# A change to a kernel

A Trainium2 kernel in Tile for eight cores. Each change is traced through the code before it is run; then its result is given, and at the end why.

## The inputs

From the reference program:

~~~python
kernel_name = 'mk_prb_d2_jaxref_r8_00fd4c'
~~~

The reference program's inputs, by name, type and shape, before any split over the cores:

~~~text
L0_attn_query: bfloat16 [2, 512, 256]
L0_attn_w_q: bfloat16 [256, 2048]
L0_attn_b_q: bfloat16 [2048]
L0_attn_w_k: bfloat16 [256, 2048]
L0_attn_b_k: bfloat16 [2048]
L0_attn_w_v: bfloat16 [256, 2048]
L0_attn_b_v: bfloat16 [2048]
L0_attn_w_o: bfloat16 [2048, 256]
L0_attn_b_o: bfloat16 [256]
L0_ffn_sim_matrix: bfloat16 [256, 32]
L0_ffn_gates: bfloat16 [32]
L0_ffn_w_q: bfloat16 [32, 64, 256]
L0_ffn_w_k: bfloat16 [32, 64, 256]
L0_ffn_w_v: bfloat16 [32, 64, 256]
L0_ffn_o_weights: bfloat16 [32, 64, 256]
L1_attn_Wq: bfloat16 [256, 256]
L1_attn_bq: bfloat16 [256]
L1_attn_Wk: bfloat16 [256, 256]
L1_attn_bk: bfloat16 [256]
L1_attn_Wv: bfloat16 [256, 256]
L1_attn_bv: bfloat16 [256]
L1_attn_Wo: bfloat16 [256, 256]
L1_attn_bo: bfloat16 [256]
L1_ffn_gate_weight: bfloat16 [8, 256]
L1_ffn_gate_up_proj: bfloat16 [8, 1024, 256]
L1_ffn_down_proj: bfloat16 [8, 256, 512]
~~~

## The kernel

This version passes the check below. Parts that the changes do not touch are left out, as marked.

~~~python
import math
from contextlib import ExitStack
import ml_dtypes
import numpy as np
import concourse.bass as bass
import concourse.tile as tile
from concourse import mybir
from concourse.libnrt import (
    PhysicalAddress,
    get_dma_mask_from_physical,
    logical_to_physical_core_id,
)
BF = mybir.dt.bfloat16
F32 = mybir.dt.float32
U32 = mybir.dt.uint32
POOL = mybir.EngineType.Pool
ALU = mybir.AluOpType
ACTF = mybir.ActivationFunctionType
AX = mybir.AxisListType
NEG = -1e30
C8 = ("core_a", "core_b", "hbm")
C4 = ("core_b", "hbm")
# ... lines 23 to 35 left out
def _peers(arm):
    base = arm.logical - arm.logical % 8
    res = []
    for r in range(8):
        ph = logical_to_physical_core_id(base + r, arm.node_id_4)
        res.append((PhysicalAddress.from_phys(ph), get_dma_mask_from_physical(arm.pa.phys, ph)))
    return res
def _pick(masks, per):
    taken = 0
    res = [0] * len(masks)
    for k in sorted(range(len(masks)), key=lambda i: bin(masks[i]).count("1")):
        free = [e for e in range(16) if (masks[k] >> e) & 1 and not (taken >> e) & 1][:per]
        assert len(free) == per, (masks, per)
        res[k] = sum(1 << e for e in free)
        taken |= res[k]
    return res
def _consts():
# ... lines 53 to 63 left out
    iota8 = np.tile(np.arange(8, dtype=np.float32)[None, :], (128, 1))
# ... lines 65 to 73 left out
    for _ in range(3):
# ... lines 75 to 92 left out
def kernel(tc, ins, outs):
    nc = tc.nc
    PE, ACT, DVE, GP, SP = nc.tensor, nc.scalar, nc.vector, nc.gpsimd, nc.sync
    ET = mybir.EngineType
    I = ins
# ... lines 98 to 105 left out
    with (
        tc.sbuf_pool(name="sb", bufs=1) as sb,
        tc.sbuf_pool(name="wk", bufs=3) as wk,
        tc.psum_pool(name="psA", bufs=3) as psA,
        tc.psum_pool(name="psB", bufs=2) as psB,
        tc.psum_pool(name="psC", bufs=3) as psC,
        tc.manual_schedule(engines={ET.PE, ET.Activation, ET.DVE, ET.Pool, ET.SP}),
    ):
        def T(shape, dt, name):
            return sb.tile(shape, dt, name=name)
        def two(shape, dt, name):
            return [T(shape, dt, name + "ab"[k]) for k in range(2)]
        recv1 = two([128, 2, 256], BF, "recv1")
        XT = two([128, 8, 2, 64], BF, "XT")
# ... lines 120 to 140 left out
        simb = T([128, 2, 32], BF, "simb")
# ... lines 142 to 147 left out
        fv = T([128, 16, 256], BF, "fv")
        SP.dma_start(out=fv[:], in_=I["L0_ffn_w_v"].rearrange("e (s h) c -> (e s) h c", s=4))
        fo = T([128, 16, 256], BF, "fo")
# ... lines 151 to 176 left out
        qkv = qk_d[:, 0, :].rearrange("p (g n c) -> p g n c", g=4, n=4)
# ... lines 178 to 182 left out
        jdv = DVE.partition_id() % 4
# ... lines 184 to 209 left out
        xnT = T([128, 2, 512], BF, "xnT")
        def ln0_stats(hf):
            for t in (2 * hf, 2 * hf + 1):
                st = wk.tile([128, 6], F32, name="bnst")
                DVE.bn_stats(out=st[:], in_=xt[:, t, :])
                DVE.bn_aggr(out=mv0[:, t, :], in_=st[:])
            ve = T([128, 2], F32, "ve0%d" % hf)
            DVE.tensor_scalar(out=ve[:], in0=mv0[:, 2 * hf:2 * hf + 2, 1], scalar1=1e-5, scalar2=None, op0=ALU.add)
            GP.tensor_tensor(out=rs0[:, 2 * hf:2 * hf + 2], in0=ve[:], in1=mh[:], op=ALU.pow)
        def ln0_norm(hf):
            for t in (2 * hf, 2 * hf + 1):
                DVE.tensor_scalar(out=xnb[:, t, :], in0=xt[:, t, :], scalar1=mv0[:, t, 0:1], scalar2=rs0[:, t:t + 1], op0=ALU.subtract, op1=ALU.mult)
        def ln0_T(hf):
            pt = psB.tile([128, 2, 256], BF, name="tpb", tag="b")
            for a in range(2):
                for t in range(2):
                    PE.transpose(pt[:, a, t * 128:(t + 1) * 128], xnb[:, 2 * hf + t, a * 128:(a + 1) * 128], ident)
            DVE.tensor_copy(out=xnT[:, :, 256 * hf:256 * hf + 256], in_=pt[:])
        bT = T([128, 12], F32, "bT")
        bqs = T([128, 4], F32, "bqs")
        def bias0():
            pb = psC.tile([128, 12], BF, name="pbias", tag="c")
            PE.transpose(pb[:], brow[:], ident[0:12, 0:12])
            DVE.tensor_copy(out=bT[:], in_=pb[:])
            DVE.tensor_scalar(out=bqs[:], in0=bT[:, 0:4], scalar1=SC0, scalar2=None, op0=ALU.mult)
        qT = T([128, 4, 512], BF, "qT")
        kT = T([128, 4, 512], BF, "kT")
        vv = T([128, 4, 4, 129], BF, "vv")
        GP.memset(vv[:, :, :, 128:129], 1.0)
        def qk_proj(h, hf):
            c0 = 256 * hf
            pq = psA.tile([128, 512], F32, name="pq", tag="a")
            for k, nm in enumerate("qk"):
                for a in range(2):
                    PE.matmul(pq[:, 256 * k:256 * k + 256], lhsT=wsb[nm][:, a, h * 128:(h + 1) * 128], rhs=xnT[:, a, c0:c0 + 256], start=a == 0, stop=a == 1)
            ACT.activation(out=qT[:, h, c0:c0 + 256], in_=pq[:, 0:256], func=ACTF.Identity, bias=bqs[:, h:h + 1], scale=SC0)
            ACT.activation(out=kT[:, h, c0:c0 + 256], in_=pq[:, 256:512], func=ACTF.Identity, bias=bT[:, 4 + h:5 + h])
        def v_proj(t):
            pv = psA.tile([128, 512], F32, name="pv", tag="a")
            for a in range(2):
                PE.matmul(pv[:], lhsT=xnT[:, a, t * 128:(t + 1) * 128], rhs=wsb["v"][:, a, :], start=a == 0, stop=a == 1)
            dst, src = vv[:, t, :, 0:128], pv[:].rearrange("p (h d) -> p h d", h=4)
            if t % 2:
                ACT.copy(out=dst, in_=src)
            else:
                DVE.tensor_copy(out=dst, in_=src)
        OT = two([128, 4, 256], BF, "OT")
        class Unit:
            def mx(self):
                self.nm = wk.tile([128, 1], F32, name="nm", bufs=6)
                DVE.tensor_reduce(out=self.nm[:], in_=self.S[:, 0:self.N], axis=AX.X, op=ALU.max, negate=True)
            def e(self):
                N = self.N
                self.P = wk.tile([128, 512], BF, name="P", bufs=5)
                ACT.activation(out=self.P[:, 0:N], in_=self.S[:, 0:N], func=ACTF.Exp, bias=self.nm[:])
            def t1(self):
                N, pp, eng = self.N, self.pp, self.ev
                self.PT = wk.tile([128, 512], BF, name="PT", bufs=4)
                if eng:
                    ACT.copy(out=self.PT[:, 0:N], in_=pp[:, 0:N])
                else:
                    DVE.tensor_copy(out=self.PT[:, 0:N], in_=pp[:, 0:N])
        pos = {}
        class U0(Unit):
            ev = 0
            def __init__(self, h, n):
                self.h, self.n, self.N = h, n, 128 * (n + 1)
            def s(self):
                h, n, N = self.h, self.n, self.N
                self.S = psA.tile([128, 512], F32, name="S", tag="a")
                PE.matmul(self.S[:, 0:N], lhsT=qT[:, h, n * 128:(n + 1) * 128], rhs=kT[:, h, 0:N], start=True, stop=True)
                PE.matmul(self.S[:, N - 128:N], lhsT=ident, rhs=maskd, start=False, stop=True, skip_group_check=True)
            def t0(self):
                pp = psB.tile([128, 512], BF, name="pp", tag="b")
                for kb in range(self.n + 1):
                    PE.transpose(pp[:, kb * 128:(kb + 1) * 128], self.P[:, kb * 128:(kb + 1) * 128], ident)
                self.pp = pp
            def p(self):
                h, n = self.h, self.n
                n2 = n % 2
                if n2 == 0:
                    pos[0] = psC.tile([128, 2, 129], F32, name="po", tag="c")
# ... lines 292 to 294 left out
                if n2:
                    rr = wk.tile([128, 2], F32, name="rr")
                    DVE.reciprocal(out=rr[:], in_=po[:, :, 128])
                    self.O = wk.tile([128, 2, 128], BF, name="On", bufs=3)
                    for k in range(2):
                        ACT.activation(out=self.O[:, k, :], in_=po[:, k, 0:128], func=ACTF.Copy, scale=rr[:, k:k + 1])
            def q(self):
                h, n = self.h, self.n
                if n % 2:
                    pt = psB.tile([128, 2, 128], BF, name="pot", tag="b")
                    for k in range(2):
                        PE.transpose(pt[:, k, :], self.O[:, k, :], ident)
                    dst = OT[n // 2][:, h, :].rearrange("p (j n i) -> p n j i", n=2, j=4)
                    src = pt[:].rearrange("p n (j i) -> p n j i", j=4)
                    if h % 2:
                        ACT.activation(out=dst, in_=src, func=ACTF.Identity, bias=bT[:, 8 + h:9 + h])
                    else:
                        DVE.tensor_scalar(out=dst, in0=src, scalar1=bT[:, 8 + h:9 + h], scalar2=None, op0=ALU.add)
        wvd = T([128, 2, 64], BF, "wvd")
        wodT = T([128, 2, 64], BF, "wodT")
        wod = T([64, 256], BF, "wod")
        cT = T([64, 128], BF, "cT")
        def gating():
            rsp = T([128, 4, 2], BF, "rsp")
            DVE.tensor_copy(out=rsp[:, :, 0], in_=rs0[:])
            DVE.tensor_tensor(out=rsp[:, :, 1], in0=rs0[:], in1=rsp[:, :, 0], op=ALU.subtract)
            mr = T([128, 4], F32, "mr")
            DVE.tensor_tensor(out=mr[:], in0=rs0[:], in1=mv0[:, :, 0], op=ALU.mult)
            mrp = T([128, 4, 2], BF, "mrp")
            DVE.tensor_copy(out=mrp[:, :, 0], in_=mr[:])
            DVE.tensor_tensor(out=mrp[:, :, 1], in0=mr[:], in1=mrp[:, :, 0], op=ALU.subtract)
            ps = psC.tile([128, 3, 2], F32, name="psr", tag="c")
            for a in range(2):
                for t in range(4):
                    PE.matmul(ps[:, a, :], lhsT=xt[:, t, a * 128:(a + 1) * 128], rhs=rsp[:, t, :], start=t == 0, stop=t == 3)
            for t in range(4):
                PE.matmul(ps[:, 2, :], lhsT=onesb[:], rhs=mrp[:, t, :], start=t == 0, stop=t == 3)
            yield
            sm = T([128, 2, 33], F32, "sm")
            simf = T([128, 2, 32], F32, "simf")
            GP.tensor_copy(out=simf[:], in_=simb[:])
            DVE.tensor_tensor(out=sm[:, :, 0:32], in0=simb[:], in1=simb[:], op=ALU.mult)
            s3 = T([128, 3], F32, "s3")
            DVE.tensor_reduce(out=s3[:], in_=ps[:], axis=AX.X, op=ALU.add)
            sr = T([128, 2], F32, "sr")
            DVE.tensor_scalar(out=sr[:], in0=s3[:, 0:2], scalar1=s3[:, 2:3], scalar2=None, op0=ALU.subtract)
            DVE.tensor_tensor(out=sm[:, :, 32], in0=sr[:], in1=sr[:], op=ALU.mult)
            srb = T([128, 2, 128], F32, "srb")
            for a in range(2):
                DVE.tensor_scalar(out=srb[:, a, :], in0=onesf[:], scalar1=sr[:, a:a + 1], scalar2=None, op0=ALU.mult)
            pn = psC.tile([128, 72], F32, name="pn", tag="c")
            for a in range(2):
                PE.matmul(pn[0:33, 64:65], lhsT=sm[:, a, :], rhs=onesf[:, 0:1], start=a == 0, stop=a == 1)
            for a in range(2):
                PE.matmul(pn[:, 0:32], lhsT=srb[:, a, :], rhs=simf[:, a, :], start=a == 0, stop=a == 1)
            yield
            nrm = T([33, 1], F32, "nrm")
# ... lines 352 to 354 left out
            rn = T([33, 1], F32, "rn")
            GP.tensor_tensor(out=rn[:], in0=nrm[:], in1=mh[0:33, 0:1], op=ALU.pow)
            yield
            th = T([128, 32], F32, "th")
            ACT.activation(out=th[:], in_=gatb[:], func=ACTF.Tanh, scale=0.5)
            dg = T([33, 33], F32, "dg")
            DVE.tensor_scalar(out=dg[:], in0=id33, scalar1=rn[:], scalar2=None, op0=ALU.mult)
            pr = psC.tile([128, 33], F32, name="prn", tag="c")
            PE.matmul(pr[:], lhsT=onesf[0:33, :], rhs=dg[:], start=True, stop=True)
            yield
            DVE.tensor_scalar(out=th[:], in0=th[:], scalar1=0.5, scalar2=0.5, op0=ALU.mult, op1=ALU.add)
            rnb = T([128, 33], F32, "rnb")
            DVE.tensor_copy(out=rnb[:], in_=pr[:])
# ... lines 368 to 371 left out
            nM = T([128, 1], F32, "nM")
            DVE.tensor_reduce(out=nM[:], in_=gr[:], axis=AX.X, op=ALU.max, negate=True)
            mk = T([128, 32], F32, "mk")
            DVE.tensor_scalar(out=mk[:], in0=lg[:], scalar1=0.0, scalar2=None, op0=ALU.is_gt)
            er = T([128, 32], F32, "er")
            ACT.activation(out=er[:], in_=gr[:], func=ACTF.Exp, bias=nM[:])
            yield
            act = T([128, 1], F32, "act")
            DVE.tensor_reduce(out=act[:], in_=mk[:], axis=AX.X, op=ALU.max)
            ina = T([128, 1], F32, "ina")
            DVE.tensor_scalar(out=ina[:], in0=act[:], scalar1=-1.0, scalar2=1.0, op0=ALU.mult, op1=ALU.add)
# ... lines 383 to 388 left out
            ce = T([128, 32], F32, "ce")
            DVE.scalar_tensor_tensor(out=ce[:], in0=lg[:], scalar=lc[:], in1=tri, op0=ALU.is_equal, op1=ALU.mult)
            DVE.tensor_tensor(out=cg[:], in0=cg[:], in1=ce[:], op=ALU.add)
            gc = T([128, 1], F32, "gc")
            DVE.tensor_scalar(out=gc[:], in0=lc[:], scalar1=0.0, scalar2=None, op0=ALU.max)
            ec = T([128, 1], F32, "ec")
            ACT.activation(out=ec[:], in_=gc[:], func=ACTF.Exp, bias=nM[:])
            yield
            rank = T([128, 1], F32, "rank")
            DVE.tensor_reduce(out=rank[:], in_=cg[:], axis=AX.X, op=ALU.add)
            fb = T([128, 1], F32, "fb")
            DVE.scalar_tensor_tensor(out=fb[:], in0=rank[:], scalar=16.0, in1=ina[:], op0=ALU.is_lt, op1=ALU.mult)
# ... lines 401 to 406 left out
            DVE.reciprocal(out=dn[:], in_=dn[:])
            DVE.scalar_tensor_tensor(out=ec[:], in0=ec[:], scalar=mc[:], in1=dn[:], op0=ALU.mult, op1=ALU.mult)
            R = T([128, 4], BF, "R")
            DVE.tensor_scalar(out=R[:], in0=rm, scalar1=ec[:], scalar2=None, op0=ALU.mult)
            yield
            for src, dst in ((fv, wvd), (fo, wodT)):
                pw = psC.tile([128, 2, 16, 4], F32, name="pw", tag="c")
                for a in range(2):
                    for h in range(16):
                        PE.matmul(pw[:, a, h, :], lhsT=src[:, h, a * 128:(a + 1) * 128], rhs=R[:], start=True, stop=True)
                DVE.tensor_copy(out=dst[:].rearrange("p a f -> p (a f)"), in_=pw[:].rearrange("p a h s -> p (a h s)"))
                yield
            pz = psC.tile([64, 256], BF, name="pz", tag="c")
            for a in range(2):
                PE.transpose(pz[:, a * 128:(a + 1) * 128], wodT[:, a, :], ident)
            DVE.tensor_copy(out=wod[:], in_=pz[:])
            xoT = T([128, 2, 4, 32], BF, "xoT")
            for a in range(2):
                DVE.tensor_copy(
                    out=xoT[:, a, :, :],
                    in_=xnT[:, a, :].rearrange("p (n j i) -> p n j i", n=4, j=4)[:, :, bass.ds(jdv, 1), :].rearrange("p n o i -> p n (o i)"),
                )
            pc = psC.tile([64, 128], F32, name="pc", tag="c")
            for a in range(2):
                PE.matmul(pc[:], lhsT=wvd[:, a, :], rhs=xoT[:, a, :, :].rearrange("p n i -> p (n i)"), start=a == 0, stop=a == 1)
            DVE.tensor_copy(out=cT[:], in_=pc[:])
            yield
        guT = T([128, 2, 1024], BF, "guT")
        dpT = T([128, 4, 256], BF, "dpT")
        gwT = T([128, 2, 8], BF, "gwT")
        bT1 = T([64, 12], F32, "bT1")
        def ffn_prep():
            pgw = psC.tile([128, 32], BF, name="pgw", tag="c")
            for a in range(2):
                PE.transpose(pgw[:, 8 * a:8 * a + 8], gw[:, a * 128:(a + 1) * 128], ident[0:8, 0:8])
            PE.transpose(pgw[0:64, 16:28], brow1[:], ident[0:12, 0:12])
            DVE.tensor_copy(out=gwT[:].rearrange("p a e -> p (a e)"), in_=pgw[:, 0:16])
            DVE.tensor_copy(out=bT1[:], in_=pgw[0:64, 16:28])
            yield
            for a in range(2):
                for hh in range(2):
                    pt = psC.tile([128, 512], BF, name="ptw", tag="c")
                    for t in range(4):
                        PE.transpose(pt[:, t * 128:(t + 1) * 128], gu[:, 4 * hh + t, a * 128:(a + 1) * 128], ident)
                    DVE.tensor_copy(out=guT[:, a, 512 * hh:512 * hh + 512], in_=pt[:])
                    yield
            for t2 in range(2):
                pt = psC.tile([128, 2, 256], BF, name="ptw", tag="c")
                for t in range(2):
                    for a in range(2):
                        PE.transpose(pt[:, t, a * 128:(a + 1) * 128], dpw[:, a, (2 * t2 + t) * 128:(2 * t2 + t + 1) * 128], ident)
                ACT.activation(out=dpT[:, 2 * t2:2 * t2 + 2, :], in_=pt[:], func=ACTF.Copy, scale=0.5)
                yield
        part = two([128, 2, 256], BF, "part")
        xT1 = two([128, 2, 64], BF, "xT1")
# ... lines 462 to 466 left out
        fin = two([64, 256], BF, "fin")
# ... lines 468 to 471 left out
        stack = ExitStack()
        def open_collective():
            nonlocal cc, s1, s2, skv, s3, s4
            GP.memset(recv4[0][:], 0)
            GP.memset(recv4[1][:], 0)
            cc = stack.enter_context(tc.collective(
                replica_groups=[list(range(8))],
                shared_outs=[t[:] for t in (*recv1, *XT, *recvK, *recvV, *recv3, *recv4)],
                sems=10,
            ))
            s1, s2, skv, s3, s4 = (cc.sems[2 * k:2 * k + 2] for k in range(5))
        def arms():
            for arm in tc.SwitchCoreId([POOL], n=256):
                yield arm.logical % 8, _peers(arm)
        def xfer(peer, mask, sem, pieces):
            d = lambda ap: bass.Dst(ap, rid=peer.rid, pnc=peer.pnc, write_sem=sem.sem)
            if len(pieces) == 1:
                return bass.RemoteDMATransfer(dma_engine_mask=mask, srcs=[pieces[0][0]], dsts=[d(pieces[0][1])], alu_op=0)
            return bass.RemoteDMATransfer(dma_engine_mask=mask, pieces=[([s], [d(t)]) for s, t in pieces], alu_op=0)
        def out_proj(hf):
            pp = psC.tile([128, 2, 256], F32, name="ppart", tag="c")
            for jp in range(2):
                for h in range(4):
                    PE.matmul(pp[:, jp, :], lhsT=OT[hf][:, h, jp * 128:(jp + 1) * 128], rhs=wo[:, h, :], start=h == 0, stop=h == 3)
            ACT.copy(out=part[hf][:], in_=pp[:])
            for me, pr in arms():
                b, m = me - me % 4, me % 4
                ms = _pick([pr[b + k][1] for k in range(4)], 4)
                cc.remote_dma_fused([
                    xfer(pr[b + k][0], ms[k], s1[hf],
                         [(part[hf][64 * (k % 2):64 * (k % 2) + 64, k // 2, :], recv1[hf][64 * (m % 2):64 * (m % 2) + 64, m // 2, :])])
                    for k in range(4)])
            cc.wait_inc(s1[hf], 16, acquire=[recv1[hf][:]])
        def token_chain(hf):
            px = psC.tile([64, 256], F32, name="px", tag="c")
            PE.matmul(px[:], lhsT=onesb[0:1, 0:64], rhs=bo[:, 0, :], start=True, stop=False)
            PE.matmul(px[:], lhsT=cT[:, 64 * hf:64 * hf + 64], rhs=wod[:], start=False, stop=False)
            for r in range(2):
                PE.matmul(px[:], lhsT=id2, rhs=recv1[hf][:, r, :], start=False, stop=r == 1)
            DVE.tensor_tensor(out=x1[hf][:], in0=px[:], in1=xo[hf][:], op=ALU.add)
            st = wk.tile([64, 6], F32, name="bnst1")
            DVE.bn_stats(out=st[:], in_=x1[hf][:])
            mv = T([64, 2], F32, "mv1%d" % hf)
            DVE.bn_aggr(out=mv[:], in_=st[:])
            ve = T([64, 1], F32, "ve1%d" % hf)
            DVE.tensor_scalar(out=ve[:], in0=mv[:, 1:2], scalar1=1e-5, scalar2=None, op0=ALU.add)
            rs = T([64, 1], F32, "rs1%d" % hf)
            GP.tensor_tensor(out=rs[:], in0=ve[:], in1=mh[0:64, 0:1], op=ALU.pow)
            yield
            xh = wk.tile([64, 256], BF, name="xh", bufs=2)
            DVE.tensor_scalar(out=xh[:], in0=x1[hf][:], scalar1=mv[:, 0:1], scalar2=rs[:], op0=ALU.subtract, op1=ALU.mult)
            pt = psC.tile([128, 2, 64], BF, name="pt1", tag="c")
            for a in range(2):
                PE.transpose(pt[:, a, :], xh[:, a * 128:(a + 1) * 128], ident[0:64, 0:64])
            DVE.tensor_copy(out=xT1[hf][:], in_=pt[:])
            xTd = wk.tile([128, 2, 2, 64], BF, name="xTd", bufs=2)
            ACT.copy(out=xTd[:], in_=pt[:].unsqueeze(2).to_broadcast([128, 2, 2, 64]))
            for me, pr in arms():
                ms = _pick([pr[k][1] for k in range(8)], 2)
                cc.remote_dma_fused([xfer(pr[k][0], ms[k], s2[hf], [(xT1[hf][:], XT[hf][:, me, :, :])]) for k in range(8)])
            cc.wait_inc(s2[hf], 16, acquire=[XT[hf][:]])
            pk = psC.tile([128, 4, 64], F32, name="pk1", tag="c")
            for g in range(4):
                for a in range(2):
                    PE.matmul(pk[:, g, :], lhsT=w1k[:, a, g * 64:g * 64 + 128], rhs=xT1[hf][:, a, :], start=a == 0, stop=a == 1)
            pv = psC.tile([64, 256], F32, name="pv1", tag="c")
            for a in range(2):
                PE.matmul(pv[:], lhsT=xT1[hf][:, a, :], rhs=w1v[:, a, :], start=a == 0, stop=a == 1)
            ACT.copy(out=V1[hf][:, :, 0:64], in_=pv[:].rearrange("p (g d) -> p g d", g=4))
            DVE.tensor_tensor(
                out=K1[hf][:], in0=pk[0:64, :, :], in1=bT1[:, 4:8].unsqueeze(2).to_broadcast([64, 4, 64]), op=ALU.add)
            for me, pr in arms():
                b, m = me - me % 4, me % 4
# ... lines 545 to 549 left out
                    for k in range(4)])
            cc.wait_inc(skv[hf], 16, acquire=[recvK[hf][:], recvV[hf][:]])
            yield
            pq = psC.tile([128, 4, 64], F32, name="pq1", tag="c")
            for g in range(4):
                for a in range(2):
                    PE.matmul(pq[:, g, :], lhsT=w1q[:, a, g * 64:g * 64 + 128], rhs=xT1[hf][:, a, :], start=a == 0, stop=a == 1)
            Q1 = wk.tile([64, 4, 64], BF, name="Q1", bufs=2)
            DVE.tensor_tensor(out=Q1[:], in0=pq[0:64, :, :], in1=bT1[:, 0:4].unsqueeze(2).to_broadcast([64, 4, 64]), op=ALU.add)
            for g in range(4):
                (DVE if g < 2 else GP).tensor_tensor(
                    out=Qz[hf][0:64, g, :].rearrange("p (n h i) -> p n h i", n=2, h=4),
                    in0=Q1[:, g, :].rearrange("p (n i) -> p n i", n=2).unsqueeze(2).to_broadcast([64, 2, 4, 32]),
                    in1=blk4.unsqueeze(1).unsqueeze(3).to_broadcast([64, 2, 4, 32]), op=ALU.mult)
            xf = wk.tile([64, 256], F32, name="xf", bufs=2)
            GP.tensor_scalar(out=xf[:], in0=x1[hf][:], scalar1=mv[:, 0:1], scalar2=rs[:], op0=ALU.subtract, op1=ALU.mult)
            xl = wk.tile([64, 256], BF, name="xl", bufs=2)
            GP.tensor_tensor(out=xl[:], in0=xf[:], in1=xh[:], op=ALU.subtract)
            yield
            yield
            pt2 = psC.tile([128, 2, 64], BF, name="pt2", tag="c")
            for a in range(2):
                PE.transpose(pt2[:, a, :], xl[:, a * 128:(a + 1) * 128], ident[0:64, 0:64])
            xTl = wk.tile([128, 2, 2, 64], BF, name="xTl", bufs=2)
            DVE.tensor_copy(out=xTl[:], in_=pt2[:].unsqueeze(2).to_broadcast([128, 2, 2, 64]))
            yield
            pr_ = psC.tile([128, 8], F32, name="prt", tag="c")
            for k, src in enumerate((xTd, xTl)):
                for a in range(2):
                    PE.matmul(pr_[:], lhsT=src[:, a, :, :].rearrange("p d t -> p (d t)"), rhs=gwT[:, a, :], start=k == 0 and a == 0, stop=k == 1 and a == 1)
            nm = lambda s: s + str(hf)
            lr = T([128, 8], F32, nm("lr"))
            DVE.tensor_copy(out=lr[:], in_=pr_[:])
            mx = T([128, 8], F32, nm("mx"))
            DVE.max(out=mx[:], in_=lr[:])
            ix = T([128, 8], U32, nm("ix"))
            DVE.max_index(out=ix[:], in_max=mx[:], in_values=lr[:])
            ixf = T([128, 2], F32, nm("ixf"))
            DVE.tensor_copy(out=ixf[:], in_=ix[:, 0:2])
            dl = T([128, 1], F32, nm("dl"))
            DVE.tensor_tensor(out=dl[:], in0=mx[:, 1:2], in1=mx[:, 0:1], op=ALU.subtract)
            e2 = T([128, 1], F32, nm("e2"))
            ACT.activation(out=e2[:], in_=dl[:], func=ACTF.Exp)
            yield
            ww = T([128, 2], F32, nm("ww"))
# ... lines 595 to 611 left out
        def ffn1(hf):
            hT = wk.tile([128, 4, 512], BF, name="hT", bufs=2)
            for it in range(4):
                pgt = psA.tile([128, 512], F32, name="pgt", tag="a")
                for a in range(2):
                    PE.matmul(pgt[:], lhsT=guT[:, a, it * 128:(it + 1) * 128], rhs=XT[hf][:, :, a, :], start=a == 0, stop=a == 1)
                put = psC.tile([128, 512], F32, name="put", tag="c")
                for a in range(2):
                    PE.matmul(put[:], lhsT=guT[:, a, 512 + it * 128:512 + (it + 1) * 128], rhs=XT[hf][:, :, a, :], start=a == 0, stop=a == 1)
                th = wk.tile([128, 512], BF, name="th", bufs=3)
                ACT.activation(out=th[:], in_=pgt[:], func=ACTF.Tanh, scale=0.5)
                sg = wk.tile([128, 512], BF, name="sg", bufs=3)
                DVE.scalar_tensor_tensor(out=sg[:], in0=th[:], scalar=1.0, in1=pgt[:], op0=ALU.add, op1=ALU.mult)
                DVE.tensor_tensor(out=hT[:, it, :], in0=put[:], in1=sg[:], op=ALU.mult)
                yield
            for rp in range(2):
                py = psC.tile([128, 2, 256], F32, name="py", tag="c")
                for r in range(2):
                    for it in range(4):
                        PE.matmul(py[:, r, :], lhsT=hT[:, it, (2 * rp + r) * 128:(2 * rp + r + 1) * 128], rhs=dpT[:, it, :], start=it == 0, stop=it == 3)
                ACT.copy(out=ysend[hf][:, 2 * rp:2 * rp + 2, :], in_=py[:])
                if rp == 0:
                    yield
            for me, pr in arms():
                ms = _pick([pr[k][1] for k in range(8)], 2)
                cc.remote_dma_fused([
                    xfer(pr[k][0], ms[k], s3[hf],
                         [(ysend[hf][64 * (k % 2):64 * (k % 2) + 64, k // 2, :], recv3[hf][64 * (me % 2):64 * (me % 2) + 64, me // 2, :])])
                    for k in range(8)])
            cc.wait_inc(s3[hf], 16, acquire=[recv3[hf][:]])
            yield
        class U1(Unit):
            @property
            def ev(self):
                return self.n % 2
            def __init__(self, g, n):
                self.g, self.n, self.N = g, n, 128 * (n + 1)
            def s(self):
                g, n, N = self.g, self.n, self.N
                hf, n2 = n // 2, n % 2
                self.S = psA.tile([128, 512], F32, name="S1", tag="a")
                for k in range(hf + 1):
                    c1 = 256 if k < hf else N
                    PE.matmul(
                        self.S[:, 256 * k:c1].rearrange("p (n r i) -> p n r i", r=4, i=32),
                        lhsT=Qz[hf][:, g, n2 * 128:(n2 + 1) * 128],
                        rhs=recvK[k][:, :, g, 0:(c1 - 256 * k) // 4].rearrange("p r (n i) -> p n r i", i=32),
                        start=True, stop=True)
                PE.matmul(self.S[:, N - 128:N], lhsT=ident, rhs=mask1[:], start=False, stop=True, skip_group_check=True)
            def t0(self):
                pp = psB.tile([128, 512], BF, name="pp1", tag="b")
                for kb in range(self.n + 1):
                    PE.transpose(pp[:, kb * 128:(kb + 1) * 128], self.P[:, kb * 128:(kb + 1) * 128], ident)
                self.pp = pp
            def p(self):
                g, n = self.g, self.n
                hf, n2 = n // 2, n % 2
                if n2 == 0:
                    pos[4] = psC.tile([128, 2, 65], F32, name="po1", tag="c")
# ... lines 671 to 673 left out
                if n2:
                    rr = wk.tile([128, 2], F32, name="rr1")
                    DVE.reciprocal(out=rr[:], in_=po[:, :, 64])
                    self.O = wk.tile([128, 2, 64], BF, name="Om")
                    for k in range(2):
                        DVE.scalar_tensor_tensor(out=self.O[:, k, :], in0=po[:, k, 0:64], scalar=rr[:, k:k + 1], in1=hmk, op0=ALU.mult, op1=ALU.mult)
            def q(self):
                g, n = self.g, self.n
                if n % 2:
                    pcm = psB.tile([64, 64], F32, name="pcm", tag="b")
                    for k in range(2):
                        PE.matmul(pcm[:, 32 * k:32 * k + 32], lhsT=self.O[:, k, :], rhs=id32, start=True, stop=True)
                    ACT.activation(out=OTc[n // 2][:, g, :], in_=pcm[:], func=ACTF.Identity, bias=bT1[:, 8 + g:9 + g])
        def final(hf):
            pf = psC.tile([64, 256], F32, name="pf", tag="c")
            PE.matmul(pf[:], lhsT=onesb[0:1, 0:64], rhs=bo[:, 1, :], start=True, stop=False)
            for e in range(4):
                PE.matmul(pf[:], lhsT=Dw[hf][:, e, :], rhs=recv3[hf][:, e, :], start=False, stop=False)
            for g in range(4):
                PE.matmul(pf[:], lhsT=OTc[hf][:, g, :], rhs=wo1[:, g, :], start=False, stop=g == 3)
            DVE.tensor_tensor(out=fin[hf][:], in0=pf[:], in1=x1[hf][:], op=ALU.add)
            for me, pr in arms():
                cc.remote_dma_fused([xfer(pr[0][0], pr[0][1], s4[hf], [(fin[hf][:, :], recv4[hf][:, me, :])])])
                if me == 0:
                    cc.wait_inc(s4[hf], 96, acquire=[recv4[hf][:]])
            for n in range(2):
                for a in range(2):
                    SP.dma_start(
                        out=out[a].rearrange("(n j i) c -> n i j c", n=4, j=4)[2 * hf + n],
                        in_=recv4[hf][32 * n:32 * n + 32, 4 * a:4 * a + 4, :])
        ln0_stats(0)
        ln0_norm(0)
        ln0_T(0)
        bias0()
        qk_proj(0, 0)
        ln0_stats(1)
        qk_proj(1, 0)
        units = [U0(h, n) for h in range(4) for n in (0, 1)] + [U0(h, n) for h in range(4) for n in (2, 3)]
        units += [None] * 4
        units += [U1(g, n) for g in range(4) for n in (0, 1)] + [U1(g, n) for g in range(4) for n in (2, 3)]
        tasks = []
        def call(f, *a):
            def g():
                f(*a)
                yield
            return g()
        def qkv_rest():
            v_proj(0)
            ln0_norm(1)
            yield
            ln0_T(1)
            qk_proj(2, 0)
            yield
            v_proj(1)
            yield
            qk_proj(3, 0)
            yield
            v_proj(2)
            yield
            qk_proj(0, 1)
            yield
            v_proj(3)
            yield
            for h in (1, 2, 3):
                qk_proj(h, 1)
                yield
        at = {
            0: [("qkv", ())],
            1: [("gating", ())],
            6: [("open", ())],
            8: [("prep", ())],
            12: [("op", (0,))],
            15: [("tok", (0,))],
            18: [("ffn", (0,))],
            21: [("op", (1,))],
            24: [("tok", (1,))],
            28: [("ffn", (1,))],
            33: [("fin", (0,))],
            40: [("fin", (1,))],
        }
        L = len(units)
        total = L + 5
        def stage(k, nm):
            if 0 <= k < L and units[k] is not None:
                getattr(units[k], nm)()
        r = 0
        while r < total or tasks or r <= max(at):
            stage(r - 3, "t0")
            stage(r, "s")
            stage(r - 1, "mx")
            stage(r - 1, "e")
            stage(r - 3, "t1")
            stage(r - 4, "p")
            stage(r - 5, "q")
            for f, a in at.get(r, ()):
                fn = dict(qkv=qkv_rest, gating=gating, prep=ffn_prep, op=out_proj, tok=token_chain, ffn=ffn1, fin=final, open=open_collective)[f]
                if f in ("op", "fin", "open"):
                    tasks.append(call(fn, *a))
                else:
                    tasks.append(fn(*a))
            for t in list(tasks):
                try:
                    next(t)
                except StopIteration:
                    tasks.remove(t)
            r += 1
        stack.close()
~~~

## The check

Each version is built for the chip and then run in the instruction-level simulator with its race detector on. The run must end, and the outputs must be finite and agree with the reference within bounds. A version can fail by a data race, a semaphore race, a deadlock, NaN or inf, wrong values, a read of memory that it has not written, or a refusal by the build. The simulator fills memory that was never written with NaN and refuses most reads of bytes that still belong to an earlier tile. Tile gives a tile its slot at its first write; tiles of one tag take their slots in the order in which the code first writes them, while other ready work may be reordered; a deadlock over slots is found when the kernel is built.

## Change 1, to the kernel above

~~~diff
--- before.py
+++ after.py
@@ -106,9 +106,9 @@
     with (
         tc.sbuf_pool(name="sb", bufs=1) as sb,
         tc.sbuf_pool(name="wk", bufs=3) as wk,
-        tc.psum_pool(name="psA", bufs=3) as psA,
+        tc.psum_pool(name="psA", bufs=2) as psA,
         tc.psum_pool(name="psB", bufs=2) as psB,
-        tc.psum_pool(name="psC", bufs=3) as psC,
+        tc.psum_pool(name="psC", bufs=4) as psC,
         tc.manual_schedule(engines={ET.PE, ET.Activation, ET.DVE, ET.Pool, ET.SP}),
     ):
         def T(shape, dt, name):
@@ -238,21 +238,25 @@
         GP.memset(vv[:, :, :, 128:129], 1.0)
         def qk_proj(h, hf):
             c0 = 256 * hf
-            pq = psA.tile([128, 512], F32, name="pq", tag="a")
+            pq = psC.tile([128, 512], F32, name="pq", tag="c")
             for k, nm in enumerate("qk"):
                 for a in range(2):
                     PE.matmul(pq[:, 256 * k:256 * k + 256], lhsT=wsb[nm][:, a, h * 128:(h + 1) * 128], rhs=xnT[:, a, c0:c0 + 256], start=a == 0, stop=a == 1)
+            yield
             ACT.activation(out=qT[:, h, c0:c0 + 256], in_=pq[:, 0:256], func=ACTF.Identity, bias=bqs[:, h:h + 1], scale=SC0)
-            ACT.activation(out=kT[:, h, c0:c0 + 256], in_=pq[:, 256:512], func=ACTF.Identity, bias=bT[:, 4 + h:5 + h])
+            DVE.tensor_scalar(out=kT[:, h, c0:c0 + 256], in0=pq[:, 256:512], scalar1=bT[:, 4 + h:5 + h], scalar2=None, op0=ALU.add)
+            yield
         def v_proj(t):
-            pv = psA.tile([128, 512], F32, name="pv", tag="a")
+            pv = psC.tile([128, 512], F32, name="pv", tag="c")
             for a in range(2):
                 PE.matmul(pv[:], lhsT=xnT[:, a, t * 128:(t + 1) * 128], rhs=wsb["v"][:, a, :], start=a == 0, stop=a == 1)
+            yield
             dst, src = vv[:, t, :, 0:128], pv[:].rearrange("p (h d) -> p h d", h=4)
             if t % 2:
                 ACT.copy(out=dst, in_=src)
             else:
                 DVE.tensor_copy(out=dst, in_=src)
+            yield
         OT = two([128, 4, 256], BF, "OT")
         class Unit:
             def mx(self):
@@ -315,6 +319,7 @@
         wod = T([64, 256], BF, "wod")
         cT = T([64, 128], BF, "cT")
         def gating():
+            yield
             rsp = T([128, 4, 2], BF, "rsp")
             DVE.tensor_copy(out=rsp[:, :, 0], in_=rs0[:])
             DVE.tensor_tensor(out=rsp[:, :, 1], in0=rs0[:], in1=rsp[:, :, 0], op=ALU.subtract)
@@ -323,6 +328,11 @@
             mrp = T([128, 4, 2], BF, "mrp")
             DVE.tensor_copy(out=mrp[:, :, 0], in_=mr[:])
             DVE.tensor_tensor(out=mrp[:, :, 1], in0=mr[:], in1=mrp[:, :, 0], op=ALU.subtract)
+            sm = T([128, 2, 33], F32, "sm")
+            simf = T([128, 2, 32], F32, "simf")
+            GP.tensor_copy(out=simf[:], in_=simb[:])
+            DVE.tensor_tensor(out=sm[:, :, 0:32], in0=simb[:], in1=simb[:], op=ALU.mult)
+            yield
             ps = psC.tile([128, 3, 2], F32, name="psr", tag="c")
             for a in range(2):
                 for t in range(4):
@@ -330,10 +340,6 @@
             for t in range(4):
                 PE.matmul(ps[:, 2, :], lhsT=onesb[:], rhs=mrp[:, t, :], start=t == 0, stop=t == 3)
             yield
-            sm = T([128, 2, 33], F32, "sm")
-            simf = T([128, 2, 32], F32, "simf")
-            GP.tensor_copy(out=simf[:], in_=simb[:])
-            DVE.tensor_tensor(out=sm[:, :, 0:32], in0=simb[:], in1=simb[:], op=ALU.mult)
             s3 = T([128, 3], F32, "s3")
             DVE.tensor_reduce(out=s3[:], in_=ps[:], axis=AX.X, op=ALU.add)
             sr = T([128, 2], F32, "sr")
@@ -342,6 +348,7 @@
             srb = T([128, 2, 128], F32, "srb")
             for a in range(2):
                 DVE.tensor_scalar(out=srb[:, a, :], in0=onesf[:], scalar1=sr[:, a:a + 1], scalar2=None, op0=ALU.mult)
+            yield
             pn = psC.tile([128, 72], F32, name="pn", tag="c")
             for a in range(2):
                 PE.matmul(pn[0:33, 64:65], lhsT=sm[:, a, :], rhs=onesf[:, 0:1], start=a == 0, stop=a == 1)
@@ -356,9 +363,11 @@
             GP.tensor_tensor(out=rn[:], in0=nrm[:], in1=mh[0:33, 0:1], op=ALU.pow)
             yield
             th = T([128, 32], F32, "th")
+            yield
             ACT.activation(out=th[:], in_=gatb[:], func=ACTF.Tanh, scale=0.5)
             dg = T([33, 33], F32, "dg")
             DVE.tensor_scalar(out=dg[:], in0=id33, scalar1=rn[:], scalar2=None, op0=ALU.mult)
+            yield
             pr = psC.tile([128, 33], F32, name="prn", tag="c")
             PE.matmul(pr[:], lhsT=onesf[0:33, :], rhs=dg[:], start=True, stop=True)
             yield
@@ -373,6 +382,7 @@
             DVE.tensor_reduce(out=nM[:], in_=gr[:], axis=AX.X, op=ALU.max, negate=True)
             mk = T([128, 32], F32, "mk")
             DVE.tensor_scalar(out=mk[:], in0=lg[:], scalar1=0.0, scalar2=None, op0=ALU.is_gt)
+            yield
             er = T([128, 32], F32, "er")
             ACT.activation(out=er[:], in_=gr[:], func=ACTF.Exp, bias=nM[:])
             yield
@@ -391,6 +401,7 @@
             DVE.tensor_tensor(out=cg[:], in0=cg[:], in1=ce[:], op=ALU.add)
             gc = T([128, 1], F32, "gc")
             DVE.tensor_scalar(out=gc[:], in0=lc[:], scalar1=0.0, scalar2=None, op0=ALU.max)
+            yield
             ec = T([128, 1], F32, "ec")
             ACT.activation(out=ec[:], in_=gc[:], func=ACTF.Exp, bias=nM[:])
             yield
@@ -409,26 +420,31 @@
             R = T([128, 4], BF, "R")
             DVE.tensor_scalar(out=R[:], in0=rm, scalar1=ec[:], scalar2=None, op0=ALU.mult)
             yield
-            for src, dst in ((fv, wvd), (fo, wodT)):
+            xoT = T([128, 2, 4, 32], BF, "xoT")
+            for k, (src, dst) in enumerate(((fv, wvd), (fo, wodT))):
                 pw = psC.tile([128, 2, 16, 4], F32, name="pw", tag="c")
                 for a in range(2):
                     for h in range(16):
                         PE.matmul(pw[:, a, h, :], lhsT=src[:, h, a * 128:(a + 1) * 128], rhs=R[:], start=True, stop=True)
+                    yield
+                    if a == 0:
+                        DVE.tensor_copy(
+                            out=xoT[:, k, :, :],
+                            in_=xnT[:, k, :].rearrange("p (n j i) -> p n j i", n=4, j=4)[:, :, bass.ds(jdv, 1), :].rearrange("p n o i -> p n (o i)"),
+                        )
+                        yield
                 DVE.tensor_copy(out=dst[:].rearrange("p a f -> p (a f)"), in_=pw[:].rearrange("p a h s -> p (a h s)"))
                 yield
             pz = psC.tile([64, 256], BF, name="pz", tag="c")
             for a in range(2):
                 PE.transpose(pz[:, a * 128:(a + 1) * 128], wodT[:, a, :], ident)
+            yield
             DVE.tensor_copy(out=wod[:], in_=pz[:])
-            xoT = T([128, 2, 4, 32], BF, "xoT")
-            for a in range(2):
-                DVE.tensor_copy(
-                    out=xoT[:, a, :, :],
-                    in_=xnT[:, a, :].rearrange("p (n j i) -> p n j i", n=4, j=4)[:, :, bass.ds(jdv, 1), :].rearrange("p n o i -> p n (o i)"),
-                )
+            yield
             pc = psC.tile([64, 128], F32, name="pc", tag="c")
             for a in range(2):
                 PE.matmul(pc[:], lhsT=wvd[:, a, :], rhs=xoT[:, a, :, :].rearrange("p n i -> p (n i)"), start=a == 0, stop=a == 1)
+            yield
             DVE.tensor_copy(out=cT[:], in_=pc[:])
             yield
         guT = T([128, 2, 1024], BF, "guT")
@@ -440,6 +456,7 @@
             for a in range(2):
                 PE.transpose(pgw[:, 8 * a:8 * a + 8], gw[:, a * 128:(a + 1) * 128], ident[0:8, 0:8])
             PE.transpose(pgw[0:64, 16:28], brow1[:], ident[0:12, 0:12])
+            yield
             DVE.tensor_copy(out=gwT[:].rearrange("p a e -> p (a e)"), in_=pgw[:, 0:16])
             DVE.tensor_copy(out=bT1[:], in_=pgw[0:64, 16:28])
             yield
@@ -448,6 +465,7 @@
                     pt = psC.tile([128, 512], BF, name="ptw", tag="c")
                     for t in range(4):
                         PE.transpose(pt[:, t * 128:(t + 1) * 128], gu[:, 4 * hh + t, a * 128:(a + 1) * 128], ident)
+                    yield
                     DVE.tensor_copy(out=guT[:, a, 512 * hh:512 * hh + 512], in_=pt[:])
                     yield
             for t2 in range(2):
@@ -455,6 +473,7 @@
                 for t in range(2):
                     for a in range(2):
                         PE.transpose(pt[:, t, a * 128:(a + 1) * 128], dpw[:, a, (2 * t2 + t) * 128:(2 * t2 + t + 1) * 128], ident)
+                yield
                 ACT.activation(out=dpT[:, 2 * t2:2 * t2 + 2, :], in_=pt[:], func=ACTF.Copy, scale=0.5)
                 yield
         part = two([128, 2, 256], BF, "part")
@@ -493,6 +512,7 @@
             for jp in range(2):
                 for h in range(4):
                     PE.matmul(pp[:, jp, :], lhsT=OT[hf][:, h, jp * 128:(jp + 1) * 128], rhs=wo[:, h, :], start=h == 0, stop=h == 3)
+            yield
             ACT.copy(out=part[hf][:], in_=pp[:])
             for me, pr in arms():
                 b, m = me - me % 4, me % 4
@@ -502,12 +522,14 @@
                          [(part[hf][64 * (k % 2):64 * (k % 2) + 64, k // 2, :], recv1[hf][64 * (m % 2):64 * (m % 2) + 64, m // 2, :])])
                     for k in range(4)])
             cc.wait_inc(s1[hf], 16, acquire=[recv1[hf][:]])
-        def token_chain(hf):
-            px = psC.tile([64, 256], F32, name="px", tag="c")
+            yield
+        def token_chain(hf, quick):
+            px = psB.tile([64, 256], F32, name="px", tag="b")
             PE.matmul(px[:], lhsT=onesb[0:1, 0:64], rhs=bo[:, 0, :], start=True, stop=False)
             PE.matmul(px[:], lhsT=cT[:, 64 * hf:64 * hf + 64], rhs=wod[:], start=False, stop=False)
             for r in range(2):
                 PE.matmul(px[:], lhsT=id2, rhs=recv1[hf][:, r, :], start=False, stop=r == 1)
+            yield
             DVE.tensor_tensor(out=x1[hf][:], in0=px[:], in1=xo[hf][:], op=ALU.add)
             st = wk.tile([64, 6], F32, name="bnst1")
             DVE.bn_stats(out=st[:], in_=x1[hf][:])
@@ -517,12 +539,16 @@
             DVE.tensor_scalar(out=ve[:], in0=mv[:, 1:2], scalar1=1e-5, scalar2=None, op0=ALU.add)
             rs = T([64, 1], F32, "rs1%d" % hf)
             GP.tensor_tensor(out=rs[:], in0=ve[:], in1=mh[0:64, 0:1], op=ALU.pow)
-            yield
+            if not quick:
+                yield
+                yield
             xh = wk.tile([64, 256], BF, name="xh", bufs=2)
             DVE.tensor_scalar(out=xh[:], in0=x1[hf][:], scalar1=mv[:, 0:1], scalar2=rs[:], op0=ALU.subtract, op1=ALU.mult)
-            pt = psC.tile([128, 2, 64], BF, name="pt1", tag="c")
+            yield
+            pt = psB.tile([128, 2, 64], BF, name="pt1", tag="b")
             for a in range(2):
                 PE.transpose(pt[:, a, :], xh[:, a * 128:(a + 1) * 128], ident[0:64, 0:64])
+            yield
             DVE.tensor_copy(out=xT1[hf][:], in_=pt[:])
             xTd = wk.tile([128, 2, 2, 64], BF, name="xTd", bufs=2)
             ACT.copy(out=xTd[:], in_=pt[:].unsqueeze(2).to_broadcast([128, 2, 2, 64]))
@@ -530,13 +556,15 @@
                 ms = _pick([pr[k][1] for k in range(8)], 2)
                 cc.remote_dma_fused([xfer(pr[k][0], ms[k], s2[hf], [(xT1[hf][:], XT[hf][:, me, :, :])]) for k in range(8)])
             cc.wait_inc(s2[hf], 16, acquire=[XT[hf][:]])
-            pk = psC.tile([128, 4, 64], F32, name="pk1", tag="c")
+            yield
+            pk = psB.tile([128, 4, 64], F32, name="pk1", tag="b")
             for g in range(4):
                 for a in range(2):
                     PE.matmul(pk[:, g, :], lhsT=w1k[:, a, g * 64:g * 64 + 128], rhs=xT1[hf][:, a, :], start=a == 0, stop=a == 1)
             pv = psC.tile([64, 256], F32, name="pv1", tag="c")
             for a in range(2):
                 PE.matmul(pv[:], lhsT=xT1[hf][:, a, :], rhs=w1v[:, a, :], start=a == 0, stop=a == 1)
+            yield
             ACT.copy(out=V1[hf][:, :, 0:64], in_=pv[:].rearrange("p (g d) -> p g d", g=4))
             DVE.tensor_tensor(
                 out=K1[hf][:], in0=pk[0:64, :, :], in1=bT1[:, 4:8].unsqueeze(2).to_broadcast([64, 4, 64]), op=ALU.add)
@@ -550,10 +578,11 @@
                     for k in range(4)])
             cc.wait_inc(skv[hf], 16, acquire=[recvK[hf][:], recvV[hf][:]])
             yield
-            pq = psC.tile([128, 4, 64], F32, name="pq1", tag="c")
+            pq = psB.tile([128, 4, 64], F32, name="pq1", tag="b")
             for g in range(4):
                 for a in range(2):
                     PE.matmul(pq[:, g, :], lhsT=w1q[:, a, g * 64:g * 64 + 128], rhs=xT1[hf][:, a, :], start=a == 0, stop=a == 1)
+            yield
             Q1 = wk.tile([64, 4, 64], BF, name="Q1", bufs=2)
             DVE.tensor_tensor(out=Q1[:], in0=pq[0:64, :, :], in1=bT1[:, 0:4].unsqueeze(2).to_broadcast([64, 4, 64]), op=ALU.add)
             for g in range(4):
@@ -567,16 +596,18 @@
             GP.tensor_tensor(out=xl[:], in0=xf[:], in1=xh[:], op=ALU.subtract)
             yield
             yield
-            pt2 = psC.tile([128, 2, 64], BF, name="pt2", tag="c")
+            pt2 = psB.tile([128, 2, 64], BF, name="pt2", tag="b")
             for a in range(2):
                 PE.transpose(pt2[:, a, :], xl[:, a * 128:(a + 1) * 128], ident[0:64, 0:64])
+            yield
             xTl = wk.tile([128, 2, 2, 64], BF, name="xTl", bufs=2)
             DVE.tensor_copy(out=xTl[:], in_=pt2[:].unsqueeze(2).to_broadcast([128, 2, 2, 64]))
             yield
-            pr_ = psC.tile([128, 8], F32, name="prt", tag="c")
+            pr_ = psB.tile([128, 8], F32, name="prt", tag="b")
             for k, src in enumerate((xTd, xTl)):
                 for a in range(2):
                     PE.matmul(pr_[:], lhsT=src[:, a, :, :].rearrange("p d t -> p (d t)"), rhs=gwT[:, a, :], start=k == 0 and a == 0, stop=k == 1 and a == 1)
+            yield
             nm = lambda s: s + str(hf)
             lr = T([128, 8], F32, nm("lr"))
             DVE.tensor_copy(out=lr[:], in_=pr_[:])
@@ -588,6 +619,7 @@
             DVE.tensor_copy(out=ixf[:], in_=ix[:, 0:2])
             dl = T([128, 1], F32, nm("dl"))
             DVE.tensor_tensor(out=dl[:], in0=mx[:, 1:2], in1=mx[:, 0:1], op=ALU.subtract)
+            yield
             e2 = T([128, 1], F32, nm("e2"))
             ACT.activation(out=e2[:], in_=dl[:], func=ACTF.Exp)
             yield
@@ -612,12 +644,13 @@
         def ffn1(hf):
             hT = wk.tile([128, 4, 512], BF, name="hT", bufs=2)
             for it in range(4):
-                pgt = psA.tile([128, 512], F32, name="pgt", tag="a")
+                pgt = psC.tile([128, 512], F32, name="pgt", tag="c")
                 for a in range(2):
                     PE.matmul(pgt[:], lhsT=guT[:, a, it * 128:(it + 1) * 128], rhs=XT[hf][:, :, a, :], start=a == 0, stop=a == 1)
                 put = psC.tile([128, 512], F32, name="put", tag="c")
                 for a in range(2):
                     PE.matmul(put[:], lhsT=guT[:, a, 512 + it * 128:512 + (it + 1) * 128], rhs=XT[hf][:, :, a, :], start=a == 0, stop=a == 1)
+                yield
                 th = wk.tile([128, 512], BF, name="th", bufs=3)
                 ACT.activation(out=th[:], in_=pgt[:], func=ACTF.Tanh, scale=0.5)
                 sg = wk.tile([128, 512], BF, name="sg", bufs=3)
@@ -629,6 +662,7 @@
                 for r in range(2):
                     for it in range(4):
                         PE.matmul(py[:, r, :], lhsT=hT[:, it, (2 * rp + r) * 128:(2 * rp + r + 1) * 128], rhs=dpT[:, it, :], start=it == 0, stop=it == 3)
+                yield
                 ACT.copy(out=ysend[hf][:, 2 * rp:2 * rp + 2, :], in_=py[:])
                 if rp == 0:
                     yield
@@ -691,6 +725,7 @@
                 PE.matmul(pf[:], lhsT=Dw[hf][:, e, :], rhs=recv3[hf][:, e, :], start=False, stop=False)
             for g in range(4):
                 PE.matmul(pf[:], lhsT=OTc[hf][:, g, :], rhs=wo1[:, g, :], start=False, stop=g == 3)
+            yield
             DVE.tensor_tensor(out=fin[hf][:], in0=pf[:], in1=x1[hf][:], op=ALU.add)
             for me, pr in arms():
                 cc.remote_dma_fused([xfer(pr[0][0], pr[0][1], s4[hf], [(fin[hf][:, :], recv4[hf][:, me, :])])])
@@ -701,15 +736,16 @@
                     SP.dma_start(
                         out=out[a].rearrange("(n j i) c -> n i j c", n=4, j=4)[2 * hf + n],
                         in_=recv4[hf][32 * n:32 * n + 32, 4 * a:4 * a + 4, :])
+            yield
         ln0_stats(0)
         ln0_norm(0)
         ln0_T(0)
         bias0()
-        qk_proj(0, 0)
+        for _ in qk_proj(0, 0):
+            pass
         ln0_stats(1)
-        qk_proj(1, 0)
         units = [U0(h, n) for h in range(4) for n in (0, 1)] + [U0(h, n) for h in range(4) for n in (2, 3)]
-        units += [None] * 4
+        units += [None] * 5
         units += [U1(g, n) for g in range(4) for n in (0, 1)] + [U1(g, n) for g in range(4) for n in (2, 3)]
         tasks = []
         def call(f, *a):
@@ -718,63 +754,55 @@
                 yield
             return g()
         def qkv_rest():
-            v_proj(0)
+            yield from qk_proj(1, 0)
             ln0_norm(1)
-            yield
+            yield from v_proj(0)
             ln0_T(1)
-            qk_proj(2, 0)
-            yield
-            v_proj(1)
-            yield
-            qk_proj(3, 0)
-            yield
-            v_proj(2)
-            yield
-            qk_proj(0, 1)
-            yield
-            v_proj(3)
-            yield
+            yield from qk_proj(2, 0)
+            yield from v_proj(1)
+            yield from qk_proj(3, 0)
+            yield from v_proj(2)
+            yield from qk_proj(0, 1)
+            yield from v_proj(3)
             for h in (1, 2, 3):
-                qk_proj(h, 1)
-                yield
+                yield from qk_proj(h, 1)
         at = {
-            0: [("qkv", ())],
-            1: [("gating", ())],
-            6: [("open", ())],
-            8: [("prep", ())],
+            0: [("qkv", ()), ("gating", ())],
+            5: [("open", ())],
+            7: [("prep", ())],
             12: [("op", (0,))],
-            15: [("tok", (0,))],
+            15: [("tok", (0, False))],
             18: [("ffn", (0,))],
-            21: [("op", (1,))],
-            24: [("tok", (1,))],
+            20: [("op", (1,))],
+            23: [("tok", (1, False))],
             28: [("ffn", (1,))],
             33: [("fin", (0,))],
-            40: [("fin", (1,))],
+            41: [("fin", (1,))],
         }
         L = len(units)
-        total = L + 5
+        total = L + 4
         def stage(k, nm):
             if 0 <= k < L and units[k] is not None:
                 getattr(units[k], nm)()
-        r = 0
-        while r < total or tasks or r <= max(at):
-            stage(r - 3, "t0")
-            stage(r, "s")
-            stage(r - 1, "mx")
-            stage(r - 1, "e")
-            stage(r - 3, "t1")
-            stage(r - 4, "p")
-            stage(r - 5, "q")
-            for f, a in at.get(r, ()):
-                fn = dict(qkv=qkv_rest, gating=gating, prep=ffn_prep, op=out_proj, tok=token_chain, ffn=ffn1, fin=final, open=open_collective)[f]
-                if f in ("op", "fin", "open"):
-                    tasks.append(call(fn, *a))
-                else:
-                    tasks.append(fn(*a))
+        def step():
             for t in list(tasks):
                 try:
                     next(t)
                 except StopIteration:
                     tasks.remove(t)
+        r = 0
+        while r < total or tasks or r <= max(at):
+            for f, a in at.get(r, ()):
+                fn = dict(qkv=qkv_rest, gating=gating, prep=ffn_prep, op=out_proj, tok=token_chain, ffn=ffn1, fin=final, open=open_collective)[f]
+                tasks.append(call(fn, *a) if f == "open" else fn(*a))
+            step()
+            stage(r - 1, "mx")
+            stage(r - 1, "e")
+            stage(r - 3, "p")
+            stage(r - 4, "q")
+            stage(r, "s")
+            stage(r - 2, "t0")
+            step()
+            stage(r - 2, "t1")
             r += 1
         stack.close()
~~~

### Trace

1. Hunks in order.
- Pools: psA 3→2, psC 3→4, psB stays 2.
- `qk_proj`, `v_proj`: become generators; tiles move from tag "a" to "c"; kT evacuation goes from ACT to DVE.
- `gating`: more yields; `sm`/`simf` earlier; `xoT` copies moved between the two `pw` halves.
- `ffn_prep`, `out_proj`, `ffn1`, `final`: a yield between matmuls and evacuation; `pgt` moves to "c".
- `token_chain`: `quick` argument; px, pt1, pk1, pq1, pt2, prt move to psB tag "b"; yields.
- Driver: five None units, new start rounds, two task steps per round, stage order mx(r-1), e(r-1), p(r-3), q(r-4), s(r), t0(r-2), step, t1(r-2).

2. Banks: 2+2+4 = 8, the eight of a partition. The moved tiles fit: px is 256 fp32 = 1 KiB, pk1 and pq1 4×64×4 = 1 KiB, pgt 2 KiB. Space closes.

3. Generators: is any called without being iterated? `for _ in qk_proj(0, 0): pass` drains the first; the others sit behind `yield from`. `call` is kept only for "open", a plain function; op, tok, ffn and fin are generators appended directly. `("tok", (0, False))` matches `token_chain(hf, quick)`. Closed.

4. New operand: `DVE.tensor_scalar(out=kT..., in0=pq[:, 256:512], scalar1=bT[...])` has one PSUM tensor input, an SBUF pointer scalar and SBUF bf16 output. It is legal and adds the same bias. ACT reads the other half of that same bank: the Trainium skill's PSUM page makes two engines reading one bank × quadrant a collision. Does anything order them? Both accesses are to tile `pq`, and Tile serializes two engines' same-bank accesses within a tensor. Closed.

5. qkv against the units. Write rNa/rNb for the first and second step of round N. pq(1,0): matmuls r0a, evacuation r0b. r1: norm(1), v(0). r2: ln0_T(1), qk(2,0). r3 v(1), r4 qk(3,0), r5 v(2), r6 qk(0,1), r7 v(3), r8 to r10 qk(1..3,1).
 s(k) runs in round k. U0(1,0) is s(2), after r0b; U0(2,0) s(4), after r2b; U0(3,0) s(6), after r4b; U0(0,2) s(8), after r6b; U0(1,2) s(10), after r8b; U0(2,2) s(12), after r9b; U0(3,2) s(14), after r10b. p(1) at r4 needs v(1) from r3b; p(9) at r12 needs v(3) from r7b. No read precedes its write.

6. Unit pipeline: unit k has s in round k, mx/e in k+1, t0/t1 in k+2, p in k+3, q in k+4. In round r, e(r-1) precedes s(r), so two psA slots suffice. t1(k) ends round k+2 before p(k). q(k) uses `self.O` from p(k) a round before. Closed.

7. gating: r0b rsp, r1a psr, r2a pn, r4a prn, r6b R, r7a pw(fv) a=0, r7b xoT half 0, r8a a=1, r8b wvd, r9a pw(fo), r9b xoT half 1, r10b wodT, r11a pz, r11b wod, r12a pc, r12b cT. rs0 for all four tiles comes from `ln0_stats(0)` and `ln0_stats(1)` before the loop. xoT reads xnT after ln0_T(1) in r2a. Both xoT halves precede pc. token_chain reads cT at r15a. `pw` matmuls are each start and stop, so the pause between halves breaks no accumulation. Some gating lines are left out.

8. psC slots: does any step need a fifth live tile before an evacuation that follows it? `po` is allocated in p of an even unit k (round k+3) and read out one round later.
- r4a: po, pq, prn = 3.
- r7: pv(3), pw, pgw, then po = 4; pv and pgw are evacuated in r7b.
- r8a: po, pq(1,1), pw, ptw = 4; p(5) frees po, r8b the rest.
- r9: pq, pw, ptw, then po = 4; r10a: po, pq, pw, ptw = 4, all emptied by r10b.
- r11: pz, ptw, po = 3. r12a: po, pc, ptw, ppart = 4.
- r13: ptw, po.
- r18a: po (from p(14) at r17), pv1, pgt, put = 4; p(15) takes no new tile.
- r20a: ppart, pgt, put = 3.
Each fourth tile fits, and the evacuations in the b step need no further slot. Closed with no margin.

9. psC later. The U1 units are indexes 21 to 36. po1 is allocated at r24, r26, ..., and held through the next odd a-step. r26a: pv1 alone, then po1. r29a: po1, pgt, put = 3. r33a: po1, py, pf = 3. Within four; a tile in the left-out token_chain tail would still leave room at r31a (po1, pgt, put and one).

10. psB, two slots, with pp, pot and pcm. tok(0): px r15a/r15b; r16 idle then xh; pt1 r17a/r17b; pk1 r18a/r18b; pq1 r19a/r19b; pt2 r20b/r21a; prt r21b/r22a; e2 r22b; tail from r23a.
 r15: px is live; q(11) writes pot, second slot, evacuated inside q; t0(13) writes pp after that release; r15b frees px; t1 frees pp. At most two. r17 is the same with q(13), r19 with q(15).
 A tile written in a b-step meets only pp, which t1 frees right after: r28b pt2 with pp(26), r29b prt with pp(27). At r30 q(26) writes pcm after prt was read in r30a and pp(27) freed in r29. tok(1): px r23a beside t0(21); pt1 r25a; pk1 r26a beside pcm of q(22), then pp after pcm. Closed.
 Do tok(0) and tok(1) both hold psB tiles? tok(0)'s last printed one, prt, is freed at r22a, before r23a.

11. Consumers. op(0) at r12a: OT[0] completes with q(7) at r11. op(1) at r20a: q(15) at r19. ffn(0) at r18a: XT[0] acquired r17b, guT r11b, dpT r13b. s(21) at r21: recvK[0] r18b, Qz[0] r19b. s(29) at r29: recvK[1] r26b, Qz[1] r27b. ffn(1) at r28: XT[1] r25b. fin(0) at r33a: q(28) at r32, recv3[0] r23b. fin(1) at r41a: q(36) at r40, recv3[1] r33b. L = 37, total = 41, and `r <= max(at)` runs round 41. tok(1) reads recv1[1] from r20b. All in order.

12. Remote semaphores: each s*[hf] keeps one send set and one wait, and sends precede their own wait in the same step. Every core traces the same Pool order, and "open" at r5 precedes the first send at r12b. Can a Pool wait block its own supply? The part, xT1, K1 and ysend producers on ACT/DVE depend on no later Pool instruction. Closed.

13. Forecast: no fault found. The riskiest access is the fourth psC tile at r7, r8 to r10, r12 and r18; `psC", bufs=4` with the b-step evacuations closes it. The left-out gating and token_chain lines keep a small doubt. The version should pass.

Verdict before the run: it passes the check (chance of passing: 87 in 100).

### Result

The version passed the check.

## Why change 1 passed

A near version deadlocked:

~~~text
concourse.bass_interp.DeadlockException: Deadlock detected!
Tile put_1441 (needed by I-1442, InstMatmult from kernel.py::652) is waiting for a slot of tag 'c' of pool 'psC' (bufs=4); all of that tag's slots are held by pgt_1438, pk1_1425, po_1149, pv1_1434.
If the tiles on a line above must be live at the same time, raise bufs= for their tag or give some of them another tag.
Core 0, ins I-1443, InstMatmult from kernel.py::652 deadlocked waiting for instruction I-1442, InstMatmult from kernel.py::652 to start in instruction I-1443
Core 0, ins I-1444, InstMatmult from kernel.py::298 deadlocked waiting for instruction I-1443, InstMatmult from kernel.py::652 to start in instruction I-1444
[cut]
~~~

From that version to this one:

~~~diff
--- before.py
+++ after.py
@@ -525,5 +525,5 @@
             yield
         def token_chain(hf, quick):
-            px = psC.tile([64, 256], F32, name="px", tag="c")
+            px = psB.tile([64, 256], F32, name="px", tag="b")
             PE.matmul(px[:], lhsT=onesb[0:1, 0:64], rhs=bo[:, 0, :], start=True, stop=False)
             PE.matmul(px[:], lhsT=cT[:, 64 * hf:64 * hf + 64], rhs=wod[:], start=False, stop=False)
@@ -546,5 +546,5 @@
             DVE.tensor_scalar(out=xh[:], in0=x1[hf][:], scalar1=mv[:, 0:1], scalar2=rs[:], op0=ALU.subtract, op1=ALU.mult)
             yield
-            pt = psC.tile([128, 2, 64], BF, name="pt1", tag="c")
+            pt = psB.tile([128, 2, 64], BF, name="pt1", tag="b")
             for a in range(2):
                 PE.transpose(pt[:, a, :], xh[:, a * 128:(a + 1) * 128], ident[0:64, 0:64])
@@ -558,5 +558,5 @@
             cc.wait_inc(s2[hf], 16, acquire=[XT[hf][:]])
             yield
-            pk = psC.tile([128, 4, 64], F32, name="pk1", tag="c")
+            pk = psB.tile([128, 4, 64], F32, name="pk1", tag="b")
             for g in range(4):
                 for a in range(2):
@@ -579,5 +579,5 @@
             cc.wait_inc(skv[hf], 16, acquire=[recvK[hf][:], recvV[hf][:]])
             yield
-            pq = psC.tile([128, 4, 64], F32, name="pq1", tag="c")
+            pq = psB.tile([128, 4, 64], F32, name="pq1", tag="b")
             for g in range(4):
                 for a in range(2):
@@ -597,5 +597,5 @@
             yield
             yield
-            pt2 = psC.tile([128, 2, 64], BF, name="pt2", tag="c")
+            pt2 = psB.tile([128, 2, 64], BF, name="pt2", tag="b")
             for a in range(2):
                 PE.transpose(pt2[:, a, :], xl[:, a * 128:(a + 1) * 128], ident[0:64, 0:64])
@@ -604,5 +604,5 @@
             DVE.tensor_copy(out=xTl[:], in_=pt2[:].unsqueeze(2).to_broadcast([128, 2, 2, 64]))
             yield
-            pr_ = psC.tile([128, 8], F32, name="prt", tag="c")
+            pr_ = psB.tile([128, 8], F32, name="prt", tag="b")
             for k, src in enumerate((xTd, xTl)):
                 for a in range(2):
~~~

The tightest place is tag "c" in round 18. In its first step `token_chain(0)` writes pk1 and pv1, and `ffn1(0)` writes pgt and put, while `po` from `p(14)` in round 17 is still unread. With pk1 on "c" that is five tiles for `bufs=4`. The passing line is `pk = psB.tile([128, 4, 64], F32, name="pk1", tag="b")`, which leaves po, pv1, pgt and put: four.

The near version's message names exactly pgt, pk1, po and pv1 as holders and put as the waiter. None can be released first, because their readers come later in the code. `p(15)` follows put on PE (likely I-1444, kernel.py::298). Its `DVE.reciprocal` and its scaling on ACT read `po` and wait for that matmul. After them on DVE and ACT come the readers of pk1, pv1 and pgt, in the round's second step. `tc.manual_schedule` lists these engines, and the printed cycle fits code order on them.

In psB pk1 fits: in round 18 only pp could join it, and `U0` index 16 is None, so pp is not written there.

The rule comes from the message: a tag cannot hold more live tiles than its `bufs`. The order of the readers comes from the code. Tile finds this while building, so no program reaches a chip.

The trace in hindsight. The forecast was right. Step 8 decided it: "r18a: po (from p(14) at r17), pv1, pgt, put = 4" recounts to four, and the near run's message lists that set plus pk1. Step 10 closes pk1's new place in psB. Step 12 is loose in "Can a Pool wait block its own supply?": `cc.wait_inc` by default executes nothing and holds no engine; later accesses of the `acquire=` buffers wait. Step 8's "r4a: po, pq, prn = 3" leaves out pn without showing that it is free: no printed line reads `pn[:, 0:32]`, and if its reader is among the left-out lines after `rnb` in r4b, pn is live too and the count is four, which still fits. The other recounted rounds and slots agree. Steps 7, 8, 9 and 12 rested in part on left-out lines of gating, token_chain and the K/V sends; the pass settles those doubts for the simulator, not for a chip.

To carry over. When a change delays PSUM evacuations past a yield and moves tiles between tags, count each tag's live tiles at the round where several task chains overlap, and check whether the readers that would free a slot stand behind the blocked write.
